# A change to a kernel

A Trainium2 kernel in raw Bass. Each change is traced through the code before it is run; then its result is given, and at the end why.

## The inputs

From the reference program:

~~~python
kernel_name = 'mk_decoder_postln_d2_seqx_r8_3a3897'
~~~

The reference program's inputs, by name, type and shape:

~~~text
x: float32 [32, 128, 128]
ctx_1024: float32 [32, 77, 128]
mask_Bx1x1xS2_if1: int32 [32, 1, 1, 77]
L0_attn_w_q: float32 [16, 64, 128]
L0_attn_w_k: float32 [16, 64, 128]
L0_attn_w_v: float32 [16, 64, 128]
L0_attn_w_o: float32 [128, 1024]
L0_xattn_Wq: float32 [128, 128]
L0_xattn_bq: float32 [128]
L0_xattn_Wk: float32 [128, 128]
L0_xattn_bk: float32 [128]
L0_xattn_Wv: float32 [128, 128]
L0_xattn_bv: float32 [128]
L0_xattn_Wo: float32 [128, 128]
L0_xattn_bo: float32 [128]
L0_xattn_w1: float32 [64, 3]
L0_xattn_b1: float32 [64]
L0_xattn_w2: float32 [64, 64]
L0_xattn_b2: float32 [64]
L0_xattn_w3: float32 [1, 64]
L0_xattn_b3: float32 [1]
L0_ffn_router_w: float32 [8, 128]
L0_ffn_expert_weights: float32 [8, 128, 128]
L1_attn_in_proj_w: float32 [512, 128]
L1_attn_conv_w: float32 [256, 1, 4]
L1_attn_conv_b: float32 [256]
L1_attn_x_proj_w: float32 [96, 256]
L1_attn_dt_proj_w: float32 [256, 64]
L1_attn_dt_proj_b: float32 [256]
L1_attn_A_log: float32 [256, 16]
L1_attn_D: float32 [256]
L1_attn_out_proj_w: float32 [128, 256]
L1_xattn_Wv: float32 [8, 8]
L1_xattn_Wk: float32 [8, 8]
L1_xattn_Wq: float32 [8, 8]
L1_xattn_Wo: float32 [128, 128]
L1_xattn_bo: float32 [128]
L1_ffn_gate_w: float32 [8, 128]
L1_ffn_w1: float32 [8, 128, 128]
L1_ffn_b1: float32 [8, 128]
L1_ffn_w2: float32 [8, 128, 128]
L1_ffn_b2: float32 [8, 128]
L1_ffn_w3: float32 [8, 128, 128]
L1_ffn_b3: float32 [8, 128]
L1_ffn_sw1: float32 [256, 128]
L1_ffn_sw2: float32 [256, 128]
L1_ffn_sw3: float32 [128, 256]
~~~

## The kernel

This version passes the check below. Parts that the changes do not touch are left out, as marked.

~~~python
from contextlib import ExitStack
import concourse.bass as bass
from concourse import mybir
F32 = mybir.dt.float32
BF16 = mybir.dt.bfloat16
I32 = mybir.dt.int32
ALU = mybir.AluOpType
ACT = mybir.ActivationFunctionType
X = mybir.AxisListType.X
P = 128
B = 32
G = 4
NG = B // G
W = G * P
# ... lines 15 to 19 left out
DI, NS, DR, KC = 256, 16, 64, 4
# ... lines 21 to 25 left out
def ones_credit(engine, pairs):
    for semaphore, count in pairs:
        engine.sem_inc(semaphore, count)
# ... lines 29 to 62 left out
def tail_act(c, act, n, bank):
# ... lines 64 to 67 left out
    act.activation(c.yTs[:, :], bank[:, :], ACT.Copy).then_inc(c.yT_copied, 1)
# ... lines 69 to 86 left out
def all_stored(c, sp):
    sp.wait_ge(c.y_stored, (c.n0 + NG) * 16 + 16)
    if not c.last:
        sp.wait_ge(c.yT_stored, (c.n0 + NG) * 16 + 16)
# ... lines 91 to 122 left out
def causal_attention(c, nc, stage):
    n0 = c.n0
    CH = 6
    S = 2 * G
    VARIANCE, RSTD, NORM, TAIL = 1, 2, 2, 4
    sem, bank = c.sem, c.bank
# ... lines 129 to 161 left out
    with nc.Block() as block:
# ... lines 163 to 277 left out
        def _(act):
# ... lines 279 to 299 left out
            def copy_probsT(g, s, half):
# ... lines 301 to 303 left out
                act.activation(probsT[:, half, :, :], probsT_bank[:, :].rearrange("p (m t) -> p m t", m=4),
                               ACT.Copy).then_inc(probsT_copied, 1)
            def copy_outT(g, s):
                act.wait_ge(pv_done, g * S + (s + 1 + 3))
                act.wait_ge(outT_used, g * S + (s + 1))
                act.activation(heads_outT[:, s % 2, :, :], outT_bank[:, :].rearrange("p (m t) -> p m t", m=4),
                               ACT.Copy).then_inc(outT_copied, 1)
# ... lines 311 to 371 left out
def cross_attention(c, nc, stage):
# ... lines 373 to 378 left out
    EXP, TURN, VALUES = (6, 8, 2) if tempered else (1, 3, 1)
    LAST = 10 if tempered else 9
    FRONT = ["k", "q", "v"] if tempered else ["k", "v"]
    SIDE = [["k", "mlp0"], ["mlp1", "mlp2", "mlp3"], ["q", "v"], []] if tempered else [[], ["k"], ["v"], []]
    BIASED, RESIDUAL, NORM, TAIL = ((2, 3), (3, 1), (3, 2), (3, 3)) if tempered else ((1, 2), (2, 0), (2, 1), (2, 3))
    sem, bank = c.sem, c.bank
# ... lines 385 to 397 left out
    ring_bank = [bank(4), bank(5)]
    pv_bank = bank(6)
    ring_done, ring_free = sem(pre + "ring_done"), sem(pre + "ring_free")
# ... lines 401 to 444 left out
    class Body:
# ... lines 446 to 448 left out
        def number(self, name):
            return self.base + self.order.index(name)
# ... lines 451 to 476 left out
    with nc.Block() as block:
        @block.sync
        def _(sp):
# ... lines 480 to 488 left out
            def load_ctx(g):
                if g > 0:
                    sp.wait_ge(ring_free, number_of_v(g - 1) + 3)
# ... lines 492 to 503 left out
            if tempered:
# ... lines 505 to 507 left out
                for g in range(NG):
# ... lines 509 to 511 left out
                    if g + 5 < NG:
# ... lines 513 to 515 left out
            else:
# ... lines 517 to 520 left out
                for g in range(NG):
                    if g + 1 < NG:
# ... lines 523 to 525 left out
                    if g + 3 < NG:
                        load_x(g + 3)
                    if g + 4 < NG:
# ... lines 529 to 531 left out
        def _(pool):
            def spread_keys(i, slot, j):
                pool.wait_ge(scores_done, i + 2)
                pool.tensor_tensor(keys[:, j, :, :], k_sb[:, slot, j, :].unsqueeze(1).broadcast_to([P, HC, SC]),
# ... lines 536 to 543 left out
            def scale(at, j):
                i, slot, own = at.at(j, EXP), (at.k + (j - EXP) // G) % 2, (j - EXP) % G
                pool.wait_ge(pv_done, i + 5)
                pool.tensor_tensor(probs[:, own, :, :], raw[:, slot * G + own, :, :],
                                   inv_t[:, own, :].unsqueeze(2).broadcast_to([P, XH, SC]),
                                   ALU.mult).then_inc(scaled, 1)
            def normalise(i, j):
                pool.wait_ge(sum_inverted, i + 1)
                inverse = row_inv[:, j, :].unsqueeze(2).broadcast_to([P, XH, SC])
                pool.tensor_tensor(probs[:, j, :, :], probs[:, j, :, :], inverse, ALU.mult).then_inc(normed, 1)
            def statistics(g, slot):
# ... lines 555 to 557 left out
                pool.tensor_tensor(qk_heads[:, :, :], qk_sum[:, :].unsqueeze(2).broadcast_to([P, G, XH]),
                                   c.w["head_of"][:, :].unsqueeze(1).broadcast_to([P, G, XH]), ALU.mult)
                pool.drain()
                pool.tensor_tensor(square[:, :, :], square[:, :, :], inv1[:, :, :], ALU.mult).then_inc(feats_ready, 1)
            def add_bias(n):
                pool.wait_ge(c.xs_loaded, (n + 1) * 16)
                pool.tensor_tensor(c.xs[:, :, :], c.xs[:, :, :], w["bo"][:, :].unsqueeze(1).broadcast_to([P, G, P]),
                                   ALU.add).then_inc(xs_biased, 1)
            def first():
                pool.wait_ge(ring_free, FRONT.index("k") + 3)
                for j in range(2):
                    spread_keys(j, 0, j)
            def body(at):
                for j in range(G):
# ... lines 572 to 575 left out
                    if tempered and j == 0 and 1 <= at.k <= NG:
                        statistics(at.g - 1, (at.k - 1) % 2)
                    if there(at.k, j, -2):
                        if j == 2:
                            pool.wait_ge(ring_free, at.number("k") + 3)
                        spread_keys(at.at(j, -2), (at.k + (j + 2) // G) % 2, (j + 2) % G)
                    if there(at.k, j, VALUES):
                        if j == VALUES:
                            pool.wait_ge(ring_free, at.number_before("v") + 3)
                        spread_values(at.at(j, VALUES), (at.k + (j - VALUES) // G) % 2, (j - VALUES) % G)
                    if (n := at.tail(j, BIASED)) is not None:
# ... lines 587 to 589 left out
                    if (n := at.tail(j, RESIDUAL)) is not None:
                        tail_pool(c, pool, n)
            ones_credit(pool, [(keys_done, 5), (v_spread_done, 5)])
# ... lines 593 to 598 left out
        def _(pe):
            def entry(number):
                pe.wait_ge(ring_free, number + 1)
            def scores(at, j):
                i = at.at(j)
                if j == 0:
                    if tempered:
                        pe.wait_ge(ring_free, at.number_before("q") + 3)
# ... lines 607 to 612 left out
                if not tempered:
                    bias = key_bias[:, bass.ds(i, 1), :].broadcast_to([P, HC, SC])
# ... lines 615 to 621 left out
            def project(g, name, number, slot):
                entry(number)
                out = ring_bank[slot]
                if name == "q":
                    pe.wait_ge(c.xTs_loaded, (g + n0 + 1) * 16)
                    last = pe.matmul(out[:, :], w["wq"][:, :], c.xTs[:, :], start=True, stop=True)
                    last.then_inc(ring_done, 1)
                elif name == "v":
# ... lines 630 to 634 left out
                    last.then_inc(ring_done, 1)
                else:
                    pe.wait_ge(c.ctx_loaded, (g + c.ctx0 + 1) * 16)
                    pe.matmul(out[:, 0:G * SC], w["wk"][:, :] if tempered else w_qk[:, :], c.ctxTs[:, :],
                              start=True, stop=True).then_inc(ring_done, 1)
            def temperature_layer(at, layer):
                number = at.number(f"mlp{layer}")
                entry(number)
                out = ring_bank[at.slot(f"mlp{layer}")]
# ... lines 644 to 650 left out
                else:
                    pe.wait_ge(ring_free, at.number(f"mlp{layer - 1}") + 3)
                    rows, weight, source = ((64, w["w1"], feats), (P, w["w2"], hidden1), (P, w["w3"], hidden2))[layer - 1]
                    last = pe.matmul(out[0:rows, 0:G * XH], weight[:, :], source[:, :], start=True, stop=True)
                last.then_inc(ring_done, 1)
            def turn(at, j, k):
# ... lines 657 to 659 left out
                entry(at.number(f"turn{j}_{k}"))
                out = ring_bank[at.slot(f"turn{j}_{k}")]
# ... lines 662 to 664 left out
                last.then_inc(ring_done, 1)
            def times_v(at, j):
                i, slot = at.at(j, TURN + 1), (at.k * G + j - TURN - 1) % (2 * G)
                pe.wait_ge(v_spread_done, i + 6)
                pe.wait_ge(ring_free, (at.number(f"turn{j - 1}_3") if j else at.number_before(f"turn{G - 1}_3")) + 3)
# ... lines 670 to 685 left out
            def first():
                for i, name in enumerate(FRONT):
                    project(0, name, i, i % 2)
            def body(at):
                def side(name):
                    if name.startswith("mlp"):
                        temperature_layer(at, int(name[3:]))
                    else:
                        project(at.g + 1, name, at.number(name), at.slot(name))
                for j in range(G):
                    turns, values = there(at.k, j, TURN), there(at.k, j, TURN + 1)
# ... lines 697 to 701 left out
                    if values:
# ... lines 703 to 711 left out
                    if values:
                        project_out(at, j)
                    if (n := at.tail(j, TAIL)) is not None and not c.last:
                        pe.wait_ge(outT_copied, at.at(j, TURN + 1) + 2 if values else B + 1)
                        if not values:
# ... lines 717 to 725 left out
        def _(act):
# ... lines 727 to 741 left out
            def take(g, p, name, number, slot):
                src = ring_bank[slot]
                act.wait_ge(ring_done, number + 1)
# ... lines 745 to 748 left out
                elif name == "v":
                    act.wait_ge(v_spread_done, g * G + 1)
                    last = act.activation(v_sb[0:SC, p, :], src[0:SC, :], ACT.Copy)
# ... lines 752 to 757 left out
                last.then_inc(ring_free, 1)
            def temperature_layer(at, layer):
                src = ring_bank[at.slot(f"mlp{layer}")]
                act.wait_ge(ring_done, at.number(f"mlp{layer}") + 1)
                out, rows, func, bias = ((feats, 3, ACT.Identity, w["feat_bias"]), (hidden1, 64, ACT.Gelu, w["b1"]),
                                         (hidden2, 64, ACT.Gelu, w["b2"]), (log_t, P, ACT.Identity, w["b3"]))[layer]
                act.activation(out[:, :], src[0:rows, 0:G * XH], func, bias=bias[:, 0:1]).then_inc(ring_free, 1)
# ... lines 765 to 769 left out
            def copy_turn(at, j, k):
                i = at.at(j, TURN)
                act.wait_ge(ring_done, at.number(f"turn{j}_{k}") + 1)
                act.wait_ge(pv_done, i + 7)
                src = ring_bank[at.slot(f"turn{j}_{k}")][0:SC, :].rearrange("p (m t) -> p m t", m=HC)
                act.activation(probsT[0:SC, (j - TURN) % 2, k * HC:(k + 1) * HC, :], src, ACT.Copy).then_inc(ring_free, 1)
            def copy_outT(at, j):
# ... lines 777 to 779 left out
                act.activation(heads_outT[:, (j - TURN - 1) % 2, :], pv_bank[:, 0:P], ACT.Copy).then_inc(outT_copied, 1)
            def first():
                for i, name in enumerate(FRONT):
                    take(0, 0, name, i, i % 2)
            def body(at):
                def side(name):
                    if name.startswith("mlp"):
                        temperature_layer(at, int(name[3:]))
                    else:
                        take(at.g + 1, (at.k + 1) % 2, name, at.number(name), at.slot(name))
                for j in range(G):
                    turns, values = there(at.k, j, TURN), there(at.k, j, TURN + 1)
# ... lines 792 to 796 left out
                    if values:
# ... lines 798 to 808 left out
                    if tempered and j == 1 and 1 <= at.k <= NG:
                        inverse_temperature(at.g - 1)
                    if (n := at.tail(j, TAIL)) is not None:
                        tail_act(c, act, n, pv_bank)
            ones_credit(act, [(ring_free, 2), (outT_copied, 1)])
            if tempered:
                ones_credit(act, [(inv_t_ready, 1)])
            act.wait_ge(zeros_set, 1)
            if not tempered:
                act.wait_ge(w_qk_done, 1)
                act.activation(w_qk[:, :], pv_bank[:, 0:P], ACT.Copy).then_inc(w_qk_copied, 1)
            run(act.Fori, first, body)
        @block.vector
        def _(dve):
            def shift(at, j):
# ... lines 824 to 827 left out
                elif there(at.k, j, G):
                    turned = at.number(f"turn{j - 1}_3") if j else at.number_before(f"turn{G - 1}_3")
                    dve.wait_ge(ring_done, turned + 1)
# ... lines 831 to 836 left out
                dve.tensor_tensor(out.rearrange("p (q m) t -> p q m t", q=NC), score_banks,
                                  largest.unsqueeze(3).broadcast_to([P, NC, HC, SC]), ALU.subtract)\
# ... lines 839 to 843 left out
            def averages(at):
                dve.wait_ge(ring_free, at.number_before("q") + 3)
# ... lines 846 to 852 left out
            def clip(at):
                dve.wait_ge(ring_free, at.number("mlp3") + 3)
# ... lines 855 to 877 left out
            def body(at):
                for j in range(G):
                    if (n := at.tail(j, RESIDUAL)) is not None:
# ... lines 881 to 893 left out
                    if tempered and j == 1 and 1 <= at.k <= NG:
                        clip(at)
                    if (n := at.tail(j, RESIDUAL)) is not None:
                        variance(n)
                    if (n := at.tail(j, NORM)) is not None:
                        tail_dve_norm(c, dve, n)
            ones_credit(dve, [(scores_done, 5), (shift_done, 1), (pv_done, 8), (out_done, 2)])
            if tempered:
                ones_credit(dve, [(sums_done, 2), (scaled, 8), (averaged, 2), (feats_ready, 1)])
# ... lines 903 to 908 left out
def route(c, nc, pre, weight, wT, finish):
    memory = ExitStack()
    sb = stage_memory(nc, memory)
    sem = lambda name: c.sem(pre + name)
# ... lines 913 to 917 left out
    parts = sb(pre + "parts", [P, B, P], BF16)
    logits_done, shift_done, exp_done = sem("logits_done"), sem("shift_done"), sem("exp_done")
    zeros_set, split, turned, copied = sem("zeros_set"), sem("split"), sem("turned"), sem("copied")
    logits = c.bank(0)[:, 0:B * E].rearrange("p (b e) -> p b e", b=B)
    with nc.Block() as block:
        @block.gpsimd
        def _(pool):
            pool.memset(parts[:], 0.0).then_inc(zeros_set, 1)
        @block.tensor
        def _(pe):
            for b in range(B):
                last = pe.matmul(c.bank(0)[:, b * E:(b + 1) * E], c.xT_all[:, b * P:(b + 1) * P], weight[:, :],
# ... lines 930 to 932 left out
            for g in range(NG):
                if g >= 2:
                    pe.wait_ge(copied, g - 1)
                for j in range(G):
                    last = pe.matmul(c.bank(1 + g % 2)[:, j * P:(j + 1) * P], parts[:, g * G + j, :],
# ... lines 938 to 940 left out
        def _(act):
            act.wait_ge(shift_done, 1)
            act.activation(probs[:, :, :], shifted[:, :, :], ACT.Exp).then_inc(exp_done, 1)
            for g in range(NG):
                act.wait_ge(turned, g + 1)
                act.activation(wT[:, g * W:(g + 1) * W], c.bank(1 + g % 2)[:, :], ACT.Copy).then_inc(copied, 1)
        @block.vector
        def _(dve):
# ... lines 949 to 951 left out
            dve.tensor_tensor(shifted[:, :, :], logits, best[:, :].unsqueeze(2).broadcast_to(wide),
# ... lines 953 to 958 left out
            dve.tensor_tensor(probs[:, :, :], probs[:, :, :], inverse[:, :].unsqueeze(2).broadcast_to(wide), ALU.mult)
            dve.drain()
            other = probs[:, :, :].unsqueeze(2).broadcast_to(square)
            own = probs[:, :, :].unsqueeze(3).broadcast_to(square)
# ... lines 963 to 965 left out
            dve.tensor_tensor(equal[:], equal[:], c.w["earlier"][:, :, :].unsqueeze(1).broadcast_to(square), ALU.mult)
# ... lines 967 to 976 left out
            high, mid, low = (parts[:, :, i * 32:i * 32 + E] for i in range(3))
# ... lines 978 to 986 left out
def broadcast_weight(c, pe, out, wT, g, e):
    return pe.matmul(out[:, :], c.part_rows[:, e:e + 1].broadcast_to([P, P]), wT[:, bass.ds(g * W, W)],
                     start=True, stop=True)
def linear_experts(c, nc, stage):
    n0 = c.n0
    sem, bank = c.sem, c.bank
    memory = ExitStack()
    sb = stage_memory(nc, memory)
    R = 4
    wT = sb("e_wT", [P, B * P], BF16)
    bias = sb("e_bias", [P, B])
    scaled = sb("e_scaled", [P, R, W])
    w_done, scaled_done, used = sem("e_w_done"), sem("e_scaled_done"), sem("e_used")
    bias_added = sem("e_bias_added")
    w_bank = [bank(1), bank(2)]
    def finish(dve, probs, chosen, w, top_sum, inverse, scratch):
# ... lines 1003 to 1008 left out
        dve.tensor_tensor(w[:, :, :], w[:, :, :], inverse[:, :].unsqueeze(2).broadcast_to([P, B, E]), ALU.mult)
# ... lines 1010 to 1014 left out
    def run(fori, group, after):
        group(0, None)
        with fori(0, NG - 1) as r:
            group(r + 1, r)
        after(NG - 1)
    with nc.Block() as block:
# ... lines 1021 to 1024 left out
        def _(pool):
            def group(g, tail):
                if tail is not None:
# ... lines 1028 to 1030 left out
        def _(pe):
            def group(g, tail):
                for s in range(E + 2):
# ... lines 1034 to 1039 left out
                    if s >= 2:
                        e = s - 2
                        pe.wait_ge(scaled_done, g * E + (e + 3))
                        for j in range(G):
                            last = pe.matmul(c.y_bank[:, j * P:(j + 1) * P], scaled[:, e % R, j * P:(j + 1) * P],
# ... lines 1045 to 1049 left out
                    if s == 7 and tail is not None:
                        turn(tail)
            def turn(g):
                if not c.last:
                    pe.wait_ge(c.yT_copied, g + n0 + 1)
                tail_pe(c, pe, g + n0, bank(3))
            run(pe.Fori, group, turn)
        @block.scalar
        def _(act):
            def group(g, tail):
                if tail is not None:
                    tail_act(c, act, tail + n0, bank(3))
            run(act.Fori, group, lambda g: tail_act(c, act, g + n0, bank(3)))
        @block.vector
        def _(dve):
            def scale(g, e):
# ... lines 1066 to 1069 left out
                dve.tensor_tensor(scaled[:, e % R, :], w_bank[e % 2][:, :], c.xTs[:, :], ALU.mult)\
                    .then_inc(scaled_done, 1)
            def add_bias(g):
                dve.wait_ge(c.xs_loaded, (g + n0 + 1) * 16)
                dve.tensor_tensor(c.xs[:, :, :], c.xs[:, :, :],
                                  bias[:, bass.ds(g * G, G)].unsqueeze(2).broadcast_to([P, G, P]), ALU.add)\
                    .then_inc(bias_added, 1)
            def variance(g):
                dve.wait_ge(used, g * E + (E + R))
                dve.wait_ge(bias_added, g + 1)
                tail_dve_variance(c, dve, g + n0)
            def group(g, tail):
                scale(g, 0)
                if tail is not None:
                    add_bias(tail)
                scale(g, 1)
                if tail is not None:
                    variance(tail)
                for e in range(2, E):
                    scale(g, e)
                    if e == 4 and tail is not None:
# ... lines 1091 to 1095 left out
            ones_credit(dve, [(scaled_done, 2), (used, R)])
            run(dve.Fori, group, after)
    memory.close()
def gated_experts(c, nc, stage):
    n0 = c.n0
    sem, bank = c.sem, c.bank
# ... lines 1102 to 1113 left out
    h_done, gate_done, hidden_done = sem("f_h_done"), sem("f_gate_done"), sem("f_hidden_done")
    gate_copied, masked, out_done = sem("f_gate_copied"), sem("f_masked"), sem("f_out_done")
    product_done, shared_summed, added, y_done = sem("f_product_done"), sem("f_shared_summed"), sem("f_added"), sem("f_y_done")
    out_bank = bank(5)
    w_bank, h_bank, gate_bank = [bank(1), bank(2)], [bank(3), bank(6)], [bank(4), bank(0)]
# ... lines 1119 to 1122 left out
    def run(fori, group, after):
        group(0, None)
        with fori(0, NG - 1) as r:
            group(r + 1, r)
        after(NG - 1)
    with nc.Block() as block:
# ... lines 1129 to 1132 left out
        def _(pool):
            def add(g, e):
                pool.wait_ge(product_done, g * NI + (NSH + e + 3))
                if e == 0:
                    pool.wait_ge(y_done, g + 1)
                    former = no_sum[:, :]
                else:
                    pool.wait_ge(added, g * E + (e + 2))
                    former = expert_sum[:, (e - 1) % 2, :]
                pool.tensor_tensor(expert_sum[:, e % 2, :], former, product[:, (NSH + e) % 2, :], ALU.add)\
                    .then_inc(added, 1)
            def group(g, tail):
                for e in range(E):
                    add(g, e)
                    if e == 0 and tail is not None:
# ... lines 1148 to 1152 left out
        def _(pe):
# ... lines 1154 to 1157 left out
            def inner(g, s):
# ... lines 1159 to 1168 left out
                pe.matmul(gate_bank[s % 2][:, :], w_gate, rhs, start=True, stop=True).then_inc(gate_done, 1)
# ... lines 1170 to 1191 left out
            def group(g, tail):
                pe.wait_ge(c.xTs_loaded, (g + n0 + 1) * 16)
                for s in range(NI + 1):
                    if s < NI:
                        inner(g, s)
                    if s == 0 and tail is not None:
# ... lines 1198 to 1208 left out
        def _(act):
            def group(g, tail):
                for s in range(NI):
# ... lines 1212 to 1217 left out
                    if s >= NSH:
                        act.wait_ge(gate_done, n + 3)
                        act.activation(gate[:, s % 2, :], gate_bank[s % 2][:, :], ACT.Identity,
                                       bias=c.w["f_b3"][:, s - NSH:s - NSH + 1]).then_inc(gate_copied, 1)
            ones_credit(act, [(hidden_done, 2)])
# ... lines 1223 to 1225 left out
        def _(dve):
            def scale(g, s):
                e = s - NSH
                dve.wait_ge(w_done, g * E + (e + 1))
                dve.wait_ge(gate_done, g * NI + (s + 1))
# ... lines 1231 to 1237 left out
            def multiply(g, s):
                n = g * NI + s
                if s < NSH:
                    dve.wait_ge(hidden_done, n + 3)
                    dve.wait_ge(gate_done, n + 3)
# ... lines 1243 to 1258 left out
            def group(g, tail):
                for s in range(NI + 1):
# ... lines 1261 to 1264 left out
                    if s == 1 and tail is not None:
# ... lines 1266 to 1268 left out
                    if s == 4 and tail is not None:
# ... lines 1270 to 1273 left out
            ones_credit(dve, [(gate_done, 2), (masked, 2), (product_done, 2), (added, 2), (y_done, 1)])
            run(dve.Fori, group, after)
    memory.close()
def mamba(c, nc, stage):
    n0 = c.n0
    sem, bank = c.sem, c.bank
    memory = ExitStack()
    sb = stage_memory(nc, memory)
    TD = DI // P
    U = NS * TD
# ... lines 1284 to 1291 stand in the diff
    dt_in = sb("m_dt_in", [P, W])
    bc, rest, rest2 = sb("m_bc", [3 * BC, W]), sb("m_rest", [3 * BC, W]), sb("m_rest2", [3 * BC, W])
    high, mid = sb("m_high", [3 * BC, W], BF16), sb("m_mid", [3 * BC, W], BF16)
    parts = sb("m_parts", [P, W], BF16)
# ... lines 1296 to 1298 left out
    delta, du = sb("m_delta", [P, TD, W]), sb("m_du", [P, TD, W])
    minus_a, diagonal = sb("m_minus_a", [P, TD, NS]), sb("m_diagonal", [P, TD, P])
    decay, state = sb("m_decay", [P, RD, W]), sb("m_state", [P, R, W])
    c_wide = sb("m_c_wide", [P, RC, W])
    read = sb("m_read", [P, RR, W])
    y = sb("m_y", [P, TD, W])
    zeros_set, a_exp, setup_done = sem("m_zeros_set"), sem("m_a_exp"), sem("m_setup_done")
    ring_done, ring_free = sem("m_ring_done"), sem("m_ring_free")
    conv_done, gate_done, u_done = sem("m_conv_done"), sem("m_gate_done"), sem("m_u_done")
    rest_done, mid_done, rest2_done, parts_ready = sem("m_rest_done"), sem("m_mid_done"), sem("m_rest2_done"), sem("m_parts_ready")
# ... lines 1309 to 1324 stand in the diff
        with fori(0, NG - 2) as r:
            group(r + 1, r + 2, r)
        group(NG - 1, None, NG - 2)
        tail(NG - 1)
    with nc.Block() as block:
# ... lines 1330 to 1333 left out
        def _(pool):
            def add_linear(h):
                pool.wait_ge(lost_done, h + 1)
                pool.tensor_tensor(positive[:, :, :], positive[:, :, :], lost[:, :, :], ALU.subtract)\
                    .then_inc(linear_done, 1)
            def group(g, h, tail):
# ... lines 1340 to 1346 stand in the diff
                        tail_pool(c, pool, tail + n0)
                    if m == 28 and h is not None:
                        add_linear(h)
            for buffer in (padded, decay, dt_in, parts):
                last = pool.memset(buffer[:], 0.0)
            last.then_inc(zeros_set, 1)
            run(pool.Fori, add_linear, group, lambda g: tail_pool(c, pool, g + n0))
# ... lines 1354 to 1361 stand in the diff
                        last.then_inc(c.xTs_used, 1)
                last.then_inc(ring_done, 1)
            def front_step(h, n):
                if n == 0:
                    pe.wait_ge(c.xTs_loaded, (h + n0 + 1) * 16)
# ... lines 1367 to 1393 stand in the diff
                pe.matmul(sum_bank[t][:, :], c.w["ident"][:, :], read[:, m % RR, :],
                          start=False, stop=(n == NS - 1)).then_inc(summed, 1)
            def project_out(g):
                pe.wait_ge(y_ready, g * TD + 4)
# ... lines 1398 to 1405 left out
            def front(h):
                for n in range(NS):
                    front_step(h, n)
            def group(g, h, tail):
                pe.wait_ge(parts_ready, g + 1)
# ... lines 1411 to 1418 stand in the diff
                    pe.matmul(sum_bank[t][:, :], diagonal[:, t, :], u[:, t, :], start=True, stop=False)
                for n in range(NS):
                    if n + 2 < NS:
                        broadcast_c(g, n + 2)
# ... lines 1423 to 1429 stand in the diff
                    if n == 5 and tail is not None:
                        tail_pe(c, pe, tail + n0, c.y_bank)
                    if n == 0 and tail is not None:
                        project_out(tail)
                for t in range(TD):
                    sum_state(g, U - TD + t)
# ... lines 1436 to 1438 left out
            pe.wait_ge(zeros_set, 1)
            pe.wait_ge(setup_done, 1)
            run(pe.Fori, front, group, tail)
# ... lines 1442 to 1449 stand in the diff
                        src = taken(h, f"in{t}")
                        act.activation(conv[:, t, :], src[:, :], ACT.Identity, scale=c.w["m_conv"][:, t, KC - 1:KC],
                                       bias=c.w["m_conv_bias"][:, t:t + 1])
                        act.activation(padded[:, t, :, KC - 1:], by_sequence(src[:, :]), ACT.Copy).then_inc(ring_free, 1)
                if n == 8:
                    for t in range(TD):
                        act.wait_ge(conv_done, h * TD + (t + 1))
                        act.activation(u[:, t, :], conv[:, t, :], ACT.Silu).then_inc(u_done, 1)
                    act.preload_act_table_set(LOG_EXP)
                    for t in range(TD):
                        act.wait_ge(gate_done, h + 1)
                        act.activation(z[:, t, :], taken(h, f"z{t}")[:, :], ACT.Copy).then_inc(ring_free, 1)
                if n == 11:
                    act.activation(dt_in[0:DR, :], taken(h, "dt")[0:DR, :], ACT.Copy).then_inc(ring_free, 1)
                    src = taken(h, "bc")
                    act.activation(high[:, :], src[0:3 * BC, :], ACT.Copy)
                    act.activation(bc[:, :], src[0:3 * BC, :], ACT.Copy).then_inc(ring_free, 1)
                if n == 13:
                    for t in range(TD):
                        src = taken(h, f"delta{t}")
                        bias = c.w["m_dt_bias"][:, t:t + 1]
                        act.activation(exp_v[:, t, :], src[:, :], ACT.Abs, bias=bias).then_inc(abs_done, 1)
                        act.activation(positive[:, t, :], src[:, :], ACT.Relu, bias=bias).then_inc(ring_free, 1)
                    act.wait_ge(abs_done, h * TD + TD)
                    act.activation(exp_v[:, :, :], exp_v[:, :, :], ACT.Exp, scale=-1.0).then_inc(exp_v_done, 1)
                if n == 13:
                    act.wait_ge(rest_done, h + 1)
                    act.activation(mid[:, :], rest[:, :], ACT.Copy).then_inc(mid_done, 1)
                if n == 14:
                    act.wait_ge(lost_done, h + 1)
                    act.activation(log_part[:, :, :], one_plus[:, :, :], ACT.Ln).then_inc(log_done, 1)
                if n == 15:
                    act.wait_ge(rest2_done, h + 1)
                    act.wait_ge(b_done, h * U + 1)
                    for rows, part in ((slice(0, BC), high), (slice(BC, 2 * BC), mid), (slice(2 * BC, 3 * BC), rest2)):
                        last = act.activation(parts[rows, :], part[rows, :], ACT.Copy)
                    last.then_inc(parts_ready, 1)
            def front(h):
# ... lines 1488 to 1496 stand in the diff
                    if n >= 1:
                        copy_c(g, n - 1)
                    for t in range(TD):
                        m = n * TD + t
                        act.wait_ge(scanned, g * U + (m + 1))
                        act.activation(by_sequence(decay[:, m % RD, :])[:, :, 1:], by_sequence(delta[:, t, :])[:, :, 1:], ACT.Exp,
                                       scale=minus_a[:, t, n:n + 1]).then_inc(decay_done, 1)
                    if n == 9 and tail is not None:
                        tail_act(c, act, tail + n0, c.y_bank)
                    if n == 6:
                        act.wait_ge(summed, g * U + RR + 1)
                        act.wait_ge(y_ready, g * TD + 2)
# ... lines 1509 to 1528 stand in the diff
                weight = c.w["m_conv"][:, t, first:first + 1]
                last = dve.scalar_tensor_tensor(out, src, weight, out, ALU.mult, ALU.add)
                if k == KC - 1:
                    last.then_inc(conv_done, 1)
            def front_step(h, m):
                if 6 <= m < 4 + KC * TD:
                    tap(h, (m - 4) // TD, m % TD)
# ... lines 1536 to 1542 stand in the diff
                    dve.tensor_scalar(one_plus[:, :, :], exp_v[:, :, :], 1.0, None, ALU.add).then_inc(one_plus_done, 1)
                if m == 26:
                    dve.wait_ge(mid_done, h + 1)
                    dve.tensor_tensor(rest2[:, :], rest[:, :], mid[:, :], ALU.subtract).then_inc(rest2_done, 1)
                if m == 26:
                    dve.wait_ge(one_plus_done, h + 1)
                    dve.scalar_tensor_tensor(lost[:, :, :], one_plus[:, :, :], -1.0, exp_v[:, :, :],
                                             ALU.add, ALU.subtract).then_inc(lost_done, 1)
            def make_delta(h):
                dve.wait_ge(linear_done, h + 1)
                dve.wait_ge(log_done, h + 1)
                dve.wait_ge(decay_done, h * U + 1)
                dve.tensor_tensor(delta[:, :, :], positive[:, :, :], log_part[:, :, :], ALU.add).then_inc(delta_done, 1)
            def make_du(h):
                dve.wait_ge(delta_done, h + 1)
                dve.tensor_tensor(du[:, :, :], delta[:, :, :], u[:, :, :], ALU.mult)
# ... lines 1559 to 1571 stand in the diff
                    dve.wait_ge(summed, g * U + (U - TD + t + 1 + RR))
                    if t == 0:
                        dve.wait_ge(gate_done, g + 2)
                        dve.wait_ge(out_done, g + 1)
# ... lines 1576 to 1583 left out
                    tail_dve_norm(c, dve, g + n0)
            def front(h):
                for m in range(U):
                    front_step(h, m)
# ... lines 1588 to 1595 stand in the diff
                    if h is not None:
                        front_step(h, m)
                    if tail is not None:
                        tail_step(tail, m)
                if h is not None:
                    make_du(h)
            def tail(g):
                for m in range(U):
# ... lines 1604 to 1610 left out
            ones_credit(dve, [(drive_done, 4), (scanned, RD), (read_done, 2 * R), (summed, RR), (y_ready, 2), (out_done, 1),
                              (decay_done, 1), (b_done, 1)])
            run(dve.Fori, front, group, tail)
    memory.close()
KEPT = ["ident", "part_rows", "minus_half"]
EARLY = ["causal", "a_wq", "a_wk", "a_wv", "a_wo"]
WEIGHTS = {
    "ident": ([P, P], F32), "part_rows": ([P, 2 * NS], F32), "causal": ([P, P], F32), "minus_half": ([P, G], F32),
# ... lines 1619 to 1622 left out
    "m_x_proj": ([P, 2, DR + 6 * NS], F32), "m_dt": ([P, DI], F32), "m_dt_bias": ([P, 2], F32),
    "m_a_log": ([P, 2, NS], F32), "m_d": ([P, 2], F32), "m_out": ([P, 2, P], F32),
# ... lines 1625 to 1637 left out
def decoder(nc, dram, out, stages=(0, 1, 2, 3, 4, 5)):
# ... lines 1639 to 1643 left out
    c.sem = nc.alloc_semaphore
    c.sb = lambda name, shape, dtype=F32: nc.alloc_sbuf_tensor(name, shape, dtype)
    psum = nc.alloc_psum_tensor("psum", [P, 8, 512], F32)
    c.psum = psum
    c.bank = lambda i: psum[:, i, :]
    c.y_bank = c.bank(7)
# ... lines 1650 to 1652 left out
    c.part_rows = c.sb("part_rows16", [P, 2 * NS], BF16)
# ... lines 1654 to 1676 left out
    with nc.Block() as block:
        @block.sync
        def _(sp):
            ones_credit(sp, [(c.resid_done, 1), (c.y_stored, 16), (c.yT_stored, 16), (c.y_transposed, 1),
# ... lines 1681 to 1691 left out
        def _(dve):
            dve.wait_ge(c.early_loaded, 16 * len(KEPT + EARLY))
            dve.tensor_copy(c.ident16[:, :], c.w["ident"][:, :])
            dve.tensor_copy(c.part_rows[:, :], c.w["part_rows"][:, :])
            dve.tensor_copy(c.causal16[:, :].rearrange("p (m t) -> p m t", m=G),
                            c.w["causal"][:, :].unsqueeze(1).broadcast_to([P, G, P]))
    for stage in stages:
        c.last = stage == stages[-1]
        c.n0 = stages.index(stage) * NG
        c.ctx0 = sum(x in (1, 4) for x in stages[:stages.index(stage)]) * NG
# ... lines 1702 to 1721 left out
def layouts(a):
# ... lines 1723 to 1725 left out
    d = {
# ... lines 1727 to 1735 left out
        "earlier": np.broadcast_to(np.arange(E)[None, :] < np.arange(E)[:, None], (P, E, E)).astype(f32),
# ... lines 1737 to 1740 left out
        "part_rows": ((token[:, None] % (2 * NS) == np.arange(2 * NS)[None, :]) & (token[:, None] < 6 * NS)).astype(f32),
# ... lines 1742 to 1752 left out
        "mask": np.broadcast_to(a["mask_Bx1x1xS2_if1"].reshape(1, B * SC), (P, B * SC)),
# ... lines 1754 to 1756 left out
        "x0_bv": np.broadcast_to(a["L0_xattn_bv"][None, :], (SC, P)), "x0_bo": np.broadcast_to(a["L0_xattn_bo"][None, :], (P, P)),
# ... lines 1758 to 1761 left out
        "x0_w3": np.broadcast_to(a["L0_xattn_w3"].T, (64, P)),
        "x0_b3": np.broadcast_to(a["L0_xattn_b3"][None, :], (P, 1)),
        "x1_wq": block_diagonal(a["L1_xattn_Wq"]), "x1_wk": block_diagonal(a["L1_xattn_Wk"]),
        "x1_wv": block_diagonal(a["L1_xattn_Wv"].T), "x1_wo": a["L1_xattn_Wo"].T,
        "x1_bo": np.broadcast_to(a["L1_xattn_bo"][None, :], (P, P)),
# ... lines 1767 to 1780 left out
~~~

## The check

Each version is built for the chip and then run in the instruction-level simulator with its race detector on. The run must end, and the outputs must be finite and agree with the reference within bounds. A version can fail by a data race, a semaphore race, a deadlock, NaN or inf, wrong values, a read of memory that it has not written, or a refusal by the build. The simulator fills memory that was never written with NaN and refuses most reads of bytes that still belong to an earlier tile.

## Change 1, to the kernel above

~~~diff
--- before.py
+++ after.py
@@ -1284,8 +1284,9 @@
     R, RD, RR, RC = 4, 8, 8, 4
     BC = 2 * NS
     LOG_EXP = "natural_log_exp_and_others"
-    ENTRIES = ["in0", "in1", "z0", "z1", "dt", "bc", "delta0", "delta1"]
-    NE = len(ENTRIES)
+    FRONT = {0: ["in0", "in1"], 5: ["z0", "z1"], 8: ["dt", "bc"], 10: ["delta0", "delta1"]}
+    FIRST = sum(FRONT.values(), [])
+    RING = ["c0", "c1"] + sum(([f"c{n + 2}"] * (n + 2 < NS) + FRONT.get(n, []) for n in range(NS)), [])
     padded = sb("m_padded", [P, TD, G, P + KC - 1])
     conv, u = sb("m_conv", [P, TD, W]), sb("m_u", [P, TD, W])
     z, gate = sb("m_z", [P, TD, W]), sb("m_gate", [P, TD, W])
@@ -1309,16 +1310,20 @@
     abs_done, exp_v_done, one_plus_done = sem("m_abs_done"), sem("m_exp_v_done"), sem("m_one_plus_done")
     log_done, lost_done, linear_done = sem("m_log_done"), sem("m_lost_done"), sem("m_linear_done")
     delta_done = sem("m_delta_done")
-    b_done, c_done, c_copied = sem("m_b_done"), sem("m_c_done"), sem("m_c_copied")
+    b_done = sem("m_b_done")
     decay_done, drive_done, scanned = sem("m_decay_done"), sem("m_drive_done"), sem("m_scanned")
     read_done, summed, y_ready = sem("m_read_done"), sem("m_summed"), sem("m_y_ready")
     out_done = sem("m_out_done")
-    drive_bank, c_bank = [bank(0), bank(1)], bank(2)
+    drive_bank = [bank(0), bank(1), bank(2)]
     ring_bank, sum_bank = [bank(3), bank(6)], [bank(4), bank(5)]
     def by_sequence(columns):
         return columns.rearrange("p (j t) -> p j t", j=G)
-    def number(h, name):
-        return h * NE + ENTRIES.index(name)
+    def front_number(h, name):
+        return FIRST.index(name) if isinstance(h, int) and h == 0 else c_number(h - 1, name)
+    def c_number(g, name):
+        return g * len(RING) + (len(FIRST) + RING.index(name))
+    def ring_slot(name):
+        return ring_bank[RING.index(name) % 2]
     def run(fori, front, group, tail):
         front(0)
         group(0, 1, None)
@@ -1340,7 +1345,7 @@
                 for m in range(U):
                     n = m // TD
                     pool.wait_ge(scanned, g * U + (m + 1 + RD))
-                    pool.wait_ge(c_copied, g * NS + (n + 2))
+                    pool.wait_ge(ring_free, c_number(g, f"c{n}") + 3)
                     pool.wait_ge(summed, g * U + (m + 1))
                     pool.tensor_tensor(read[:, m % RR, :], state[:, m % R, :], c_wide[:, n % RC, :], ALU.mult).then_inc(read_done, 1)
                     if m == 5 and tail is not None:
@@ -1354,8 +1359,8 @@
         @block.tensor
         def _(pe):
             def entry(h, name, products):
-                pe.wait_ge(ring_free, number(h, name) + 1)
-                out = ring_bank[ENTRIES.index(name) % 2]
+                pe.wait_ge(ring_free, front_number(h, name) + 1)
+                out = ring_slot(name)
                 for i, (rows, weights, operand) in enumerate(products):
                     last = pe.matmul(out[0:rows, :], weights, operand, start=(i == 0), stop=(i == len(products) - 1))
                     if name == "dt" and i == 0:
@@ -1367,27 +1372,28 @@
                     for t in range(TD):
                         entry(h, f"in{t}", [(P, c.w["m_in"][:, t * P:(t + 1) * P], c.xTs[:, :])])
                 for t in range(TD):
-                    if n == 4 + t:
+                    if n == 5:
                         entry(h, f"z{t}", [(P, c.w["m_in"][:, (TD + t) * P:(TD + t + 1) * P], c.xTs[:, :])])
-                if n == 7:
+                if n == 8:
                     pe.wait_ge(u_done, h * TD + TD)
                     entry(h, "dt", [(DR, c.w["m_x_proj"][:, t, 0:DR], u[:, t, :]) for t in range(TD)])
                 if n == 8:
                     entry(h, "bc", [(3 * BC, c.w["m_x_proj"][:, t, DR:DR + 3 * BC], u[:, t, :]) for t in range(TD)])
-                if n == 9:
-                    pe.wait_ge(ring_free, number(h, "dt") + 3)
+                if n == 10:
+                    pe.wait_ge(ring_free, front_number(h, "dt") + 3)
                 for t in range(TD):
-                    if n == 9 + t:
+                    if n == 10:
                         entry(h, f"delta{t}", [(P, c.w["m_dt"][:, t * P:(t + 1) * P], dt_in[:, :])])
             def broadcast_b(g, m):
                 n = m // TD
-                pe.wait_ge(scanned, g * U + (m - 1 + RD))
-                pe.matmul(drive_bank[m % 2][:, :], c.part_rows[:, n:n + 1].broadcast_to([P, P]), parts[:, :],
+                former = m - 3 if m >= 3 else max(x for x in range(U) if x % 3 == m) - U
+                pe.wait_ge(scanned, g * U + (former + 1 + RD))
+                pe.matmul(drive_bank[m % 3][:, :], c.part_rows[:, n:n + 1].broadcast_to([P, P]), parts[:, :],
                           start=True, stop=True).then_inc(b_done, 1)
             def broadcast_c(g, n):
-                pe.wait_ge(c_copied, g * NS + (n + 1))
-                pe.matmul(c_bank[:, :], c.part_rows[:, NS + n:NS + n + 1].broadcast_to([P, P]), parts[:, :],
-                          start=True, stop=True).then_inc(c_done, 1)
+                pe.wait_ge(ring_free, c_number(g, f"c{n}") + 1)
+                pe.matmul(ring_slot(f"c{n}")[:, :], c.part_rows[:, NS + n:NS + n + 1].broadcast_to([P, P]), parts[:, :],
+                          start=True, stop=True).then_inc(ring_done, 1)
             def sum_state(g, m):
                 n, t = m // TD, m % TD
                 pe.wait_ge(read_done, g * U + (m + 1 + 2 * R))
@@ -1411,8 +1417,6 @@
                 broadcast_b(g, 0)
                 broadcast_c(g, 0)
                 broadcast_b(g, 1)
-                if h is not None:
-                    front_step(h, 0)
                 broadcast_c(g, 1)
                 pe.wait_ge(y_ready, g * TD + 2)
                 for t in range(TD):
@@ -1423,7 +1427,7 @@
                     for t in range(TD):
                         if n + 1 < NS:
                             broadcast_b(g, (n + 1) * TD + t)
-                        if n > 0 and t == 0 and h is not None:
+                        if t == 0 and h is not None:
                             front_step(h, n)
                         if n > 0:
                             sum_state(g, (n - 1) * TD + t)
@@ -1442,8 +1446,8 @@
         @block.scalar
         def _(act):
             def taken(h, name):
-                act.wait_ge(ring_done, number(h, name) + 1)
-                return ring_bank[ENTRIES.index(name) % 2]
+                act.wait_ge(ring_done, front_number(h, name) + 1)
+                return ring_slot(name)
             def front_step(h, n):
                 if n == 3:
                     for t in range(TD):
@@ -1488,9 +1492,9 @@
                 for n in range(NS):
                     front_step(h, n)
             def copy_c(g, n):
-                act.wait_ge(c_done, g * NS + (n + 1))
+                act.wait_ge(ring_done, c_number(g, f"c{n}") + 1)
                 act.wait_ge(read_done, (g * NS + n) * TD + 2)
-                act.activation(c_wide[:, n % RC, :], c_bank[:, :], ACT.Copy).then_inc(c_copied, 1)
+                act.activation(c_wide[:, n % RC, :], ring_slot(f"c{n}")[:, :], ACT.Copy).then_inc(ring_free, 1)
             def group(g, h, tail):
                 act.wait_ge(delta_done, g + 1)
                 for n in range(NS):
@@ -1509,20 +1513,21 @@
                         act.activation(gate[:, :, :], z[:, :, :], ACT.Silu).then_inc(gate_done, 1)
                         if h is None:
                             act.preload_act_table_set(LOG_EXP)
+                    if n == NS - 1:
+                        copy_c(g, n)
                     if h is not None:
                         front_step(h, n)
-                copy_c(g, NS - 1)
             act.preload_act_table_set(LOG_EXP)
             act.activation(minus_a[:, :, :], c.w["m_a_log"][:, :, :], ACT.Exp).then_inc(a_exp, 1)
             act.wait_ge(zeros_set, 1)
             act.wait_ge(setup_done, 1)
-            ones_credit(act, [(ring_free, 2), (c_copied, 1), (gate_done, 1)])
+            ones_credit(act, [(ring_free, 2), (gate_done, 1)])
             run(act.Fori, front, group, lambda g: tail_act(c, act, g + n0, c.y_bank))
         @block.vector
         def _(dve):
             def tap(h, k, t):
                 if k == 1:
-                    dve.wait_ge(ring_free, number(h, f"in{t}") + 3)
+                    dve.wait_ge(ring_free, front_number(h, f"in{t}") + 3)
                 first = KC - 1 - k
                 src = padded[:, t, :, first:first + P]
                 out = by_sequence(conv[:, t, :])
@@ -1536,7 +1541,7 @@
                     if m % TD == TD - 1:
                         dve.drain()
                 if m == 22:
-                    dve.wait_ge(ring_free, number(h, "bc") + 3)
+                    dve.wait_ge(ring_free, front_number(h, "bc") + 3)
                     dve.tensor_tensor(rest[:, :], bc[:, :], high[:, :], ALU.subtract).then_inc(rest_done, 1)
                 if m == 25:
                     dve.wait_ge(exp_v_done, h + 1)
@@ -1559,13 +1564,13 @@
                 dve.drain()
             def drive_unit(g, m):
                 dve.wait_ge(b_done, g * U + (m + 2))
-                dve.tensor_tensor(drive_bank[m % 2][:, :], drive_bank[m % 2][:, :], du[:, m % TD, :],
+                dve.tensor_tensor(drive_bank[m % 3][:, :], drive_bank[m % 3][:, :], du[:, m % TD, :],
                                   ALU.mult).then_inc(drive_done, 1)
             def scan_unit(g, m):
                 dve.wait_ge(decay_done, g * U + (m + 2))
                 dve.wait_ge(drive_done, g * U + (m + 5))
                 dve.wait_ge(read_done, g * U + (m + 1 + R))
-                dve.tensor_tensor_scan(state[:, m % R, :], decay[:, m % RD, :], drive_bank[m % 2][:, :], 0.0,
+                dve.tensor_tensor_scan(state[:, m % R, :], decay[:, m % RD, :], drive_bank[m % 3][:, :], 0.0,
                                        ALU.mult, ALU.add).then_inc(scanned, 1)
             def gated_output(g):
                 for t in range(TD):
@@ -1588,8 +1593,10 @@
                 make_delta(h)
                 make_du(h)
             def group(g, h, tail):
+                drive_unit(g, 0)
                 for m in range(U):
-                    drive_unit(g, m)
+                    if m + 1 < U:
+                        drive_unit(g, m + 1)
                     if m == U - 1 and h is not None:
                         make_delta(h)
                     scan_unit(g, m)
~~~

### Trace

1. The diff, hunk by hunk.
 - `ENTRIES`/`NE` become `FRONT`, `FIRST`, `RING`.
 - `c_done` and `c_copied` go. `drive_bank` becomes banks 0, 1, 2. `number` becomes `front_number`/`c_number`, and slots come from `ring_slot` (banks 3, 6).
 - Pool: the wait on `c_copied` becomes one on `ring_free`.
 - PE `entry`: new number and slot. z moves to n == 5, dt to 8, both deltas to 10.
 - PE `broadcast_b`: m % 3 with `former`. `broadcast_c` uses the ring.
 - PE group: `front_step(h, 0)` moves into the loop at n = 0.
 - ACT: `taken` and `copy_c` use the ring, c15 is copied at n = NS - 1, and the `c_copied` credit goes.
 - DVE: the waits use `front_number`, drive banks are m % 3, and drive runs one unit ahead of the scan.

2. The `RING` list, with NS = 16: c0 0, c1 1, c2 2, in0 3, in1 4, c3 5, c4 6, c5 7, c6 8, c7 9, z0 10, z1 11, c8 12, c9 13, c10 14, dt 15, bc 16, c11 17, c12 18, delta0 19, delta1 20, c13 21, c14 22, c15 23. The length is 24. `FIRST` is in0, in1, z0, z1, dt, bc, delta0, delta1, numbers 0 to 7. Both lengths are even, so in steady state the parity of the absolute number equals the parity of the `RING` index.

3. Drive banks. Does `broadcast_b` overwrite a bank not yet scanned? For m = 0, `former` is 30 - 32 = -2, and the wait is `scanned >= 32g + 7`. With RD = 8 credits that is 32g - 1 scans, which covers unit 30 of the previous group. For m = 1 it is 32g scans (unit 31), for m = 2 it is 32g - 2 (unit 29). For m = 17 it needs unit 14. Each is the last user of its bank, because `tensor_tensor_scan` reads the bank and increments `scanned` itself.

4. Does driving ahead upset the scan? `drive_unit(g, m+1)` waits `b_done >= 32g + m + 3`, which is m + 2 broadcasts after one credit. `scan_unit` waits `drive_done >= 32g + m + 5` with 4 credits, so m + 1 drives. For m + 1 = 3, the bank-0 broadcast needs scan 0, which DVE issues before `drive_unit(g, 3)`. No cycle arises there. Bank 2 had only `c_bank` as its user in this stage, and that name is gone.

5. Steady order on the ring. PE issues c(n+2), then the b broadcast of t == 0, then `front_step(h, n)`. That gives c0, c1, c2, in0, in1, c3, and so on, matching `RING`. ACT at n = 3 copies c2 and then takes in0, in1. At n = 8 it takes c7, z0, z1. At n = 11 it takes c10, dt, bc. At n = 13 it takes c12, delta0, delta1. At n = 15 it takes c14, c15. The orders agree. For group 3, base 3·24 + 8 = 80: c3 is number 85 and waits `ring_free >= 86`, meaning 84 frees (0 to 83), and number 83 was its bank's last user. That is right while a number and its bank have matching parity.

6. Does the same hold in the prologue `front(0)`? There `front_number` returns the index in `FIRST`, while `ring_slot` still returns `RING.index(name) % 2`. The table is:
 - in0: number 0, slot 1 (bank 6)
 - in1: number 1, slot 0 (bank 3)
 - z0: number 2, slot 0 (bank 3)
 - z1: number 3, slot 1 (bank 6)
 - dt: number 4, slot 1 (bank 6)
 - bc: number 5, slot 0; delta0: number 6, slot 1; delta1: number 7, slot 0.
 So in1 and z0 are neighbours in number and share bank 3. z1 and dt likewise share bank 6.

7. The wait for z0. `pe.wait_ge(ring_free, front_number(h, name) + 1)` is `ring_free >= 3`. `ones_credit(act, [(ring_free, 2), ...])` supplies 2, and one more comes when ACT finishes the `padded` copy of in0. Nothing asks for in1's release, which would be 4. ACT then reads bank 3 for t = 1: `act.activation(conv[:, t, :], src[:, :], ACT.Identity, ...)` and the `padded` copy, which alone carries in1's `ring_free` increment.

8. Does another PE wait close it? Between in1 at n = 0 and z0 at n == 5 the printed `front_step` has none, and `front` simply calls the steps. `u_done` is waited for only at dt, after z0. So PE starts z0's matmul into bank 3 on in0's release, just as ACT turns to reading in1 from bank 3. They are unordered. The Trainium skill's PSUM page states that a TensorE write and a ScalarE read in one bank and quadrant at once is a collision, with no arbitration.

9. The dt entry has the same shape. It waits `ring_free >= 5` (in0, in1, z0 freed) plus `u_done`. ACT increments `u_done` before its z copies, so z1 may still be unread in bank 6 when dt writes it. A second race in the prologue.

10. From prologue to group 0: c0 is number 8, slot 0, and delta1 is number 7, slot 0. The wait `ring_free >= 9` covers only delta0, but `pe.wait_ge(parts_ready, g + 1)` comes first, and ACT issues the parts copies at n == 15, after the delta reads at n == 13. ACT's queue is strict FIFO and the increment is at completion. c1, number 9, waits for delta1 as well.

11. The last group, `group(NG - 1, None, NG - 2)`. Its base is 7·24 + 8 = 176, which equals the 8 + 7·24 entries issued before. c0, c1, c2 are 176 to 178. As h is None, in0 and in1 are never issued, yet c3 is still number 181 and waits `ring_free >= 182`. After c0 to c2 are freed the value is 2 + 179 = 181. ACT's `copy_c(7, 3)` wants `ring_done >= 182`, while only 179 arrive. No printed line adds the skipped counts, and both hunks for `broadcast_c` and the ones credit show none. That is a hang at the end of the stage.

12. Remaining waits. Pool waits `ring_free >= c_number + 3`, which is its own c released after 2 credits, and is sound for groups 0 to 6. `copy_c` waits `read_done >= (16g + n)·2 + 2`; with 8 credits that is 2(16g + n) - 6 reads, hence c_wide slot n - 4 is consumed. DVE's in, bc waits with + 3 ask for the entry's own release. No operand form changes: the broadcasts still write full 512-column fp32 banks.

13. Weighing. Three faults stand: the unordered bank-3 write of z0 over in1's read in the first front, the second race of step 9, and the hang in the last group. The first race is met at the start of the stage on every schedule, since PE's only gate is in0's release and ACT still has both in1 reads to do. The hang lies seven groups later. The forecast is a data race, with a deadlock as the alternative if the race were not reported first.

Verdict before the run: it fails with a data race (chance of passing: 2 in 100).

### Result

The version failed with a data race.

~~~text
PsumBankConflict: PSUM bank conflict (core 0): Activation READ(psum) and the earlier PE WRITE(psum) both use PSUM bank 3, partitions 0-31, and nothing orders them: the earlier instruction is PE instruction #4267 and engine Activation is only synchronized with PE instructions through #4266.
Prior Instruction I-7589 :  PE Matmult wait:S[m_ring_free]>=3 out=[dt.float32@psum_set+1536:[[4096, 128], [1, 512]]] in=[dt.float32@xTs_set:[[512, 128], [1, 512]], dt.float32@w_m_in_set+256:[[512, 128], [1, 128]]] start_tensor_calc=True stop_tensor_calc=True tile_size=(128, 128) tile_position=(0, 0)  update:S[m_ring_done]++1
Current Instruction I-8349 : ACT Activation wait:S[m_ring_done]>=2 out=[dt.float32@m_conv_set+512:[[1024, 128], [1, 512]]] in=[dt.float32@psum_set+1536:[[4096, 128], [1, 512]], dt.float32@w_m_conv_bias_set+1:[[2, 128], [1, 1]], dt.float32@w_m_conv_set+7:[[8, 128], [1, 1]], 0] func=ActivationFunctionType.Identity 
~~~

## Trying a fix

Steps 6 and 7 found it: PE `m_ring_free>=3` is z0's write to bank 3, Activation `m_ring_done>=2` is in1's read. Slots must follow number parity in each issue order. Numbering the last group's c entries contiguously also mends step 11's hang; one shared order serves both.

~~~diff
--- before.py
+++ after.py
@@ -1322,7 +1322,13 @@
         return FIRST.index(name) if isinstance(h, int) and h == 0 else c_number(h - 1, name)
     def c_number(g, name):
-        return g * len(RING) + (len(FIRST) + RING.index(name))
-    def ring_slot(name):
-        return ring_bank[RING.index(name) % 2]
+        return g * len(RING) + (len(FIRST) + ring_order(g).index(name))
+    def ring_order(g):
+        if isinstance(g, int) and g < 0:
+            return FIRST
+        if isinstance(g, int) and g == NG - 1:
+            return [f"c{n}" for n in range(NS)]
+        return RING
+    def ring_slot(g, name):
+        return ring_bank[ring_order(g).index(name) % 2]
     def run(fori, front, group, tail):
         front(0)
@@ -1361,5 +1367,5 @@
             def entry(h, name, products):
                 pe.wait_ge(ring_free, front_number(h, name) + 1)
-                out = ring_slot(name)
+                out = ring_slot(h - 1, name)
                 for i, (rows, weights, operand) in enumerate(products):
                     last = pe.matmul(out[0:rows, :], weights, operand, start=(i == 0), stop=(i == len(products) - 1))
@@ -1393,5 +1399,5 @@
             def broadcast_c(g, n):
                 pe.wait_ge(ring_free, c_number(g, f"c{n}") + 1)
-                pe.matmul(ring_slot(f"c{n}")[:, :], c.part_rows[:, NS + n:NS + n + 1].broadcast_to([P, P]), parts[:, :],
+                pe.matmul(ring_slot(g, f"c{n}")[:, :], c.part_rows[:, NS + n:NS + n + 1].broadcast_to([P, P]), parts[:, :],
                           start=True, stop=True).then_inc(ring_done, 1)
             def sum_state(g, m):
@@ -1448,5 +1454,5 @@
             def taken(h, name):
                 act.wait_ge(ring_done, front_number(h, name) + 1)
-                return ring_slot(name)
+                return ring_slot(h - 1, name)
             def front_step(h, n):
                 if n == 3:
@@ -1495,5 +1501,5 @@
                 act.wait_ge(ring_done, c_number(g, f"c{n}") + 1)
                 act.wait_ge(read_done, (g * NS + n) * TD + 2)
-                act.activation(c_wide[:, n % RC, :], ring_slot(f"c{n}")[:, :], ACT.Copy).then_inc(ring_free, 1)
+                act.activation(c_wide[:, n % RC, :], ring_slot(g, f"c{n}")[:, :], ACT.Copy).then_inc(ring_free, 1)
             def group(g, h, tail):
                 act.wait_ge(delta_done, g + 1)
~~~

In the prologue z0 now takes in0's bank, which `ring_free >= 3` frees, and dt takes z0's. The last group numbers c0 to c15 as 176 to 191, so c3 waits for 180, which c0 and c1 supply. Both bases are even, so banks still alternate. The main risk is a second fault in the DVE order: driving one unit ahead could close a cycle with a tail step in left-out lines. Chance of passing: 84 in 100.

The patched version passed the check.

The run confirms that the two parts of the patch pass together: the slots by issue order and the last group's own numbering. Neither was tested alone, and the patched version was not run on a chip. The patch cures the fault, since z0 now reuses the bank that its wait frees. It adds no wait and keeps the shared ring, the three drive banks and the drive ahead. The risk that the forecast named, a guess at left-out tail lines, did not show.

## Why change 1 failed

Waiting for the release of entry number - 2 protects a bank only if entries alternate banks in number order. The rule comes from the code: 2 credits, and a wait for number + 1. Before the change, number and slot both came from `ENTRIES`, whose length 8 is even.

A chip would be harmed too (not run): the matmul can replace in1 before it is read, and the Trainium skill's PSUM page makes the overlap itself a collision.

The trace in hindsight. Steps 6 and 7 decided it: the table of number against slot, then the wait that only in0's release meets.

The second race of step 9, dt over z1 in bank 6 (dt waits for 5: 2 credits and the releases of in0, in1, z0), is real by the code. It is gone from the patched version, where dt takes slot 0 and z1 slot 1.

The hang of step 11 also recounts: c3 of the last group waits for 182, while at most 2 + 179 = 181 arrive. The failing run stopped before it, so that hang was never observed. In the patched version `ring_order` gives that group the c entries alone, so c3 becomes number 179, and the last group runs to its end.

To carry over. When a ring's entries get a new order, check for the prologue, steady groups and last group separately, and where one meets the next, that each entry's wait covers the release of the last entry in the same bank, or that another wait does. Check too that every number a wait counts is really issued, or its count supplied in another way.
